# A change to a kernel

A Trainium2 kernel in raw Bass. Each change is traced through the code before it is run; then its result is given, and at the end why.

## The inputs

From the reference program:

~~~python
kernel_name = 'mk_seq_preln_d1_jaxref_r8_72a439'
_drawn_inputs = setup_inputs
def setup_inputs(seed: int=0):
    np.random.seed(seed)
    _w = jnp.asarray
    def _L0_attn_setup():
        import jax, jax.numpy as jnp
        import numpy as np
        B, N, D = (4, 512, 128)
        H, F = (16, 128)
        HD = D // H
        key = jax.random.key(seed)
        k1, k2, k3, k4, k5 = jax.random.split(key, 5)
        x = jax.random.normal(k1, (B, N, D), dtype=jnp.float32)
        W_qkv = jax.random.normal(k2, (3 * D, D), dtype=jnp.float32) * np.sqrt(2.0 / D)
        proj = jax.random.normal(k3, (H, HD, F), dtype=jnp.float32) / np.sqrt(HD)
        W_out = jax.random.normal(k4, (D, D), dtype=jnp.float32) * np.sqrt(2.0 / D)
        b_out = jnp.zeros((D,), dtype=jnp.float32)
        return {'x': x, 'W_qkv': W_qkv, 'proj': proj, 'W_out': W_out, 'b_out': b_out}
    _L0_attn_in = _L0_attn_setup()
    def _L0_ffn_setup():
        import jax, jax.numpy as jnp
        import numpy as np
        EMBED_DIM = 128
        HIDDEN_DIM = 512
        NUM_EXPERTS = 8
        TOP_K = 2
        key = jax.random.key(seed)
        ks = jax.random.split(key, 4)
        std1 = float(np.sqrt(2.0 / EMBED_DIM))
        std2 = float(np.sqrt(2.0 / HIDDEN_DIM))
        x = jax.random.normal(ks[0], (1, 256, EMBED_DIM), dtype=jnp.float32)
        w_router = jax.random.normal(ks[1], (EMBED_DIM, NUM_EXPERTS), dtype=jnp.float32) * 0.02
        w1 = jax.random.normal(ks[2], (NUM_EXPERTS, EMBED_DIM, HIDDEN_DIM), dtype=jnp.float32) * std1
        b1 = jnp.zeros((NUM_EXPERTS, HIDDEN_DIM), dtype=jnp.float32)
        w2 = jax.random.normal(ks[3], (NUM_EXPERTS, HIDDEN_DIM, EMBED_DIM), dtype=jnp.float32) * std2
        b2 = jnp.zeros((NUM_EXPERTS, EMBED_DIM), dtype=jnp.float32)
        return {'x': x, 'w_router': w_router, 'w1': w1, 'b1': b1, 'w2': w2, 'b2': b2}
    _L0_ffn_in = _L0_ffn_setup()
    _d = {'L0_attn_x': _L0_attn_in['x'], 'L0_attn_W_qkv': _L0_attn_in['W_qkv'], 'L0_attn_proj': _L0_attn_in['proj'], 'L0_attn_W_out': _L0_attn_in['W_out'], 'L0_attn_b_out': _L0_attn_in['b_out'], 'L0_ffn_w_router': _L0_ffn_in['w_router'], 'L0_ffn_w1': _L0_ffn_in['w1'], 'L0_ffn_b1': _L0_ffn_in['b1'], 'L0_ffn_w2': _L0_ffn_in['w2'], 'L0_ffn_b2': _L0_ffn_in['b2']}
    _x0 = _d['L0_attn_x']
    _d['L0_attn_x'] = jax.random.normal(jax.random.fold_in(jax.random.key(seed), 1), (8, 256, 128), dtype=_x0.dtype)
    del _x0
    return _d
def setup_inputs(seed=0):
    import zlib
    import numpy as np
    out = dict(_drawn_inputs(seed))
    spreads = {'L0_attn_b_out': (0.0, 0.1), 'L0_ffn_b1': (0.0, 0.377), 'L0_ffn_b2': (0.0, 0.378)}
    factors = {}
    for name, (base, spread) in spreads.items():
        noise = np.random.default_rng([zlib.crc32(name.encode()), seed]).standard_normal(out[name].shape)
        drawn = base * np.exp(spread * noise) if base else spread * noise
        out[name] = jnp.asarray(drawn.astype(out[name].dtype))
    for name, factor in factors.items():
        out[name] = (out[name] * factor).astype(out[name].dtype)
    return out
~~~

## The kernel

This version passes the check below. Parts that the changes do not touch are left out, as marked.

~~~python
import math
from contextlib import ExitStack
import concourse.bass as bass
from concourse import mybir
F32 = mybir.dt.float32
F32R = mybir.dt.float32r
BF16 = mybir.dt.bfloat16
U32 = mybir.dt.uint32
I32 = mybir.dt.int32
ALU = mybir.AluOpType
ACT = mybir.ActivationFunctionType
AX = mybir.AxisListType
P = 128
D = 128
B, N = 8, 256
T = B * N // P
TPB = N // P
H, HD, F = 16, 8, 128
G = 4
HG = H // G
KS = 97
U = 16
RING = 4
# ... lines 24 to 27 left out
E, HID = 8, 512
C = HID // P
# ... lines 30 to 32 left out
RT = 4
NR = T // RT
ROW = 130
# ... lines 36 to 41 stand in the diff
XS = 6
WS = 4
YS = 4
GS = 3
MS = 4
# ... lines 47 to 55 stand in the diff
            return ctx.enter_context(nc.sbuf_tensor(name, shape, dt))
        def ps(name, shape):
            return ctx.enter_context(nc.psum_tensor(name, shape, F32))
        def sem(name):
            return ctx.enter_context(nc.semaphore(name))
        ident_s = sb("ident_s", [P, P])
# ... lines 62 to 70 left out
        b2_s = sb("b2_s", [E, D])
        upper_s = sb("upper_s", [P, P])
        upper_b = sb("upper_b", [P, P], BF16)
        ones_b = sb("ones_b", [P, P], BF16)
        cv = sb("cv", [P, CV_COLS])
        dest_s = sb("dest_s", [P, 2, T], U32)
# ... lines 77 to 79 left out
        x_all = sb("x_all", [P, T, D])
# ... lines 81 to 85 left out
        v_all = sb("v_all", [P, T, D])
        v_z = sb("v_z", [P, 2, TPB, H, 2 * SLOT])
        stack = sb("stack", [P, 2, G, 2, N], F32R)
        exps = sb("exps", [P, RING, 512])
# ... lines 90 to 97 left out
        mv2 = sb("mv2", [P, TPB, 2])
        rstd2 = sb("rstd2", [P, TPB])
        xn2 = sb("xn2", [P, 2, 2, RT, ROW])
        xn2T = sb("xn2T", [D, 2, N])
        lmax = sb("lmax", [P, T])
        ls = sb("ls", [P, T, E])
        lexp = sb("lexp", [P, T, E])
        lsum = sb("lsum", [P, T])
# ... lines 106 to 110 left out
        mask = sb("mask", [P, T, E], BF16)
        run = sb("run", [P, NR, E], BF16)
        part = sb("part", [P, E])
        rank_s = sb("rank_s", [P, RT, E])
        prod = sb("prod", [P, RT, 2, E])
# ... lines 116 to 121 stand in the diff
        rowf = sb("rowf", [P, NB])
        rowi = sb("rowi", [P, NB], I32)
        ei = sb("ei", [P, NB], I32)
        tag = sb("tag", [P, MS, 2, 2])
        b1_blk = sb("b1_blk", [P, WS, C])
        endi = sb("endi", [P, E], I32)
        xn = feats[:, 0:2, :].rearrange("p k (j d) -> p k j d", d=D)
        proj_raw = feats[0:KS - 1, 4:8, :].rearrange("p a n -> p (a n)")
        xnT = exps[:, 0:2, :]
# ... lines 131 to 141 stand in the diff
        tag_u = tag[:].bitcast(U32)
        gate = of_spare(T * E).rearrange("p (t e) -> p t e", e=E)
        over = of_spare(E * E).rearrange("p (e j) -> p e j", e=E)
        past = of_spare(NB * E).rearrange("p (k e) -> p k e", e=E)
        pastn = of_spare(NB * E).rearrange("p (k e) -> p k e", e=E)
# ... lines 147 to 154 left out
        gel_lo = [lo_flat[:, 2 * GT * k:2 * GT * (k + 1)].rearrange("p (a n) -> p a n", n=GT) for k in range(GS)]
        x_hi = [hi_flat[:, 2 * GT * GS + BT * k:2 * GT * GS + BT * (k + 1)] for k in range(WS)]
# ... lines 157 to 163 stand in the diff
        def cvec_of(name):
            return cv[:, CV[name][0]:CV[name][1]]
        feat_ps = ps("feat_ps", [P, RING, 512])
        kv_ps = ps("kv_ps", [P, 512])
        at_ps = ps("at_ps", [P, 512])
        mix_ps = ps("mix_ps", [P, 512])
        x_ps = ps("x_ps", [P, 512])
        y_ps = [mix_ps[:].rearrange("p (j n) -> p j n", j=2), at_ps[:].rearrange("p (j n) -> p j n", j=2)]
# ... lines 172 to 177 stand in the diff
        projw_in = sem("projw_in")
# ... lines 179 to 205 left out
        atT_sb = sem("atT_sb")
# ... lines 207 to 214 left out
        y_back = [sem(f"y_back_{g}") for g in range(NG)]
# ... lines 216 to 222 left out
        l2_rstd = sem("l2_rstd")
        l2_xn = sem("l2_xn")
        xn2T_ps = sem("xn2T_ps")
        xn2T_sb = sem("xn2T_sb")
        logit_mm = sem("logit_mm")
        whi_done = sem("whi_done")
        wlo_done = sem("wlo_done")
# ... lines 230 to 236 left out
        rank_done = sem("rank_done")
        pos_done = sem("pos_done")
# ... lines 239 to 247 stand in the diff
        filled = sem("filled")
        gate_done = sem("gate_done")
        gateT_ps = sem("gateT_ps")
        gateT_sb = sem("gateT_sb")
        bias_mm = sem("bias_mm")
        bias_done = sem("bias_done")
        w1_in = [sem(f"w1_in_{s}") for s in range(WS)]
# ... lines 255 to 257 left out
        xlo_done = sem("xlo_done")
        hid_mm = sem("hid_mm")
        gelu_done = sem("gelu_done")
# ... lines 261 to 266 left out
        y_sent = [sem(f"y_sent_{s}") for s in range(YS)]
# ... lines 268 to 275 left out
        def _(sp):
# ... lines 277 to 308 left out
            for b in range(2, B):
# ... lines 310 to 312 left out
                stack_batch(b)
# ... lines 314 to 320 stand in the diff
                s = k % WS
                if k >= WS:
                    sp.wait_ge(hid_mm, C * (k - WS + 1))
                    sp.wait_ge(gelu_done, C * (k - WS + 1))
                e = sp.value_load(ei[0:1, k:k + 1], min_val=0, max_val=E - 1)
                sp.dma_start(w1_slot_f[s], w1_f[:, bass.ds(e, 1), :, :]).then_inc(w1_in[s], 16)
                sp.dma_start(b1_blk[:, s, :], b1_s[:, bass.ds(e, 1), :]).then_inc(w1_in[s], 16)
            def rows_of(k):
                s = k % XS
                if k >= XS:
                    sp.wait_ge(xT_mm, k - XS + 1)
                    sp.wait_ge(tag_done, k - XS + 1)
# ... lines 333 to 361 stand in the diff
                sp.dma_start(ov[:, g * per:(g + 1) * per, :], x_b[:, g * per:(g + 1) * per, :]).then_inc(stored, 16)
            sp.wait_ge(stored, 16 * NG)
        @block.gpsimd
        def _(pool):
# ... lines 366 to 389 left out
            def v_z_of(b):
                pool.wait_ge(v_done, b // 2 + 1)
                if b >= 2:
                    pool.wait_ge(feat_used, b * U - (2 * U - 8))
# ... lines 394 to 417 stand in the diff
                                   ALU.subtract).then_inc(wlo_done, 1)
                pool.tensor_tensor(w2[:, e, :, 1, :], w_raw[:, e % 2, 1, :].rearrange("p (c d) -> p c d", d=D),
                                   w2[:, e, :, 0, :].bitcast(F32), ALU.subtract).then_inc(wlo_done, 1)
            def send(r, c):
                t0, t1 = tiles_of(r)
                pool.wait_ge(gates_done, r + 1)
                pool.wait_ge(pos_done, r + 1)
                pool.wait_ge(dest_set, 4 * (r + 1))
                if c:
                    pool.wait_ge(xn2_twice, 2 * (r + 1))
                else:
                    pool.wait_ge(l2_xn, t1)
# ... lines 430 to 436 stand in the diff
                    norm_of(b - 2)
                if b + 1 < B:
                    v_z_of(b + 1)
                if b == 0:
                    pool.wait_ge(consts_in, 16 * CONSTS)
                    pool.wait_ge(ln_xn, T)
# ... lines 443 to 454 stand in the diff
            for k in range(NB):
                s = k % YS
                pool.wait_ge(tag_done, k + 1)
                for j in range(2):
                    pool.wait_ge(yout_done, 2 * k + j + 1)
                    pool.indirect_dma_start(out=y2, out_offset=bass.IndirectOffsetOnAxis(tag_u[:, k % MS, j, 0:1], 0),
                                            in_=y_out[s][:, j, :], in_offset=None, bounds_check=2 * T * P - 1,
                                            oob_is_err=False).then_inc(y_sent[s], 16)
        @block.vector
        def _(dve):
# ... lines 465 to 470 left out
            def norm_of(c):
                dve.wait_ge(ln_rstd, c + 1)
                if c >= 2:
                    dve.wait_ge(xnT_ps, c - 1)
                for j in range(TC):
                    t = c * TC + j
                    dve.tensor_scalar(xn[:, c % 2, j, :], x_all[:, t, :], mv[:, t, 0:1], rstd[:, t:t + 1],
                                      ALU.subtract, ALU.mult).then_inc(ln_xn, 1)
            def lo_of(c):
                dve.wait_ge(hi_done, c + 1)
                cs = slice(c * TC * P, (c + 1) * TC * P)
                dve.tensor_tensor(qk_lo[:, :, cs], feat_ps[:, 2 * (c % 2):2 * (c % 2) + 2, :],
# ... lines 483 to 488 stand in the diff
            stats_of(1)
            norm_of(0)
# ... lines 491 to 529 left out
            def link(ins):
                nonlocal steps
                steps += 1
                ins.then_inc(route, 1)
            def linked():
                dve.wait_ge(route, steps)
            def over_experts(a, n):
                return a.rearrange("p (t o) -> p t o", o=1).to_broadcast((P, n, E))
# ... lines 538 to 552 left out
            def top_index_of(r):
                t0, t1 = tiles_of(r)
                dve.wait_ge(topped, r + 1)
                for t in range(t0, t1):
                    ins = dve.max_index(topi[:, t, :], top8[:, t, :], ls[:, t, :])
                link(ins)
            def topf_of(r):
                t0, t1 = tiles_of(r)
                linked()
                link(dve.tensor_copy(topf[:, t0:t1, :], topi[:, t0:t1, 0:2]))
# ... lines 563 to 606 left out
            def rsum_of(r):
                t0, t1 = tiles_of(r)
                linked()
                link(dve.reciprocal(lsum[:, t0:t1], lsum[:, t0:t1]))
            def gates_of(r):
# ... lines 612 to 624 stand in the diff
                    if b * U + u >= FR:
# ... lines 626 to 641 left out
                    if b in (4, 6) and u in behind:
                        behind[u]((b - 4) // 2)
                    if b >= 1 and u == 15:
# ... lines 645 to 669 stand in the diff
            top_of(r)
            top_index_of(r)
            topf_of(r)
# ... lines 673 to 678 stand in the diff
            posu_of(r)
# ... lines 680 to 720 stand in the diff
                    dve.wait_ge(hid_mm, C * (k - WS + 1))
                dve.tensor_tensor(x_lo[k % WS], xT_ps[k % 2][:, 0:BT], x_hi[k % WS].bitcast(F32),
                                  ALU.subtract).then_inc(xlo_done, 1)
            def gel_hi_of(k):
                dve.wait_ge(gelu_done, C * k + 2)
# ... lines 726 to 761 left out
            y_of(NB - 2)
# ... lines 763 to 768 stand in the diff
                dve.tensor_tensor(x_g[:, g, :], y_in[:, g, 1, :], x_g[:, g, :], ALU.add).then_inc(res_done, 1)
        @block.scalar
        def _(act):
            def xnT_of(c):
# ... lines 773 to 775 left out
                act.copy(xnT[:, c % 2, :], xnT_bank(c)[:]).then_inc(xnT_sb, 1)
# ... lines 777 to 796 left out
            def atT_of(b):
                act.wait_ge(feat_used, b * U + U)
                act.copy(atT[:], at_ps[:]).then_inc(atT_sb, 1)
            def attnT_of(b):
                act.wait_ge(attnT_ps, b + 1)
                act.copy(attnT[:], at_ps[:, 0:N]).then_inc(attnT_sb, 1)
            def xn2T_of(b):
# ... lines 804 to 815 stand in the diff
                act.wait_ge(shifted, r + 1)
                act.activation(lexp[:, t0:t1, :], ls[:, t0:t1, :], ACT.Exp).then_inc(lexp_done, 1)
                act.wait_ge(topped, r + 1)
                act.activation(etop[:, t0:t1, :], top8[:, t0:t1, 0:2], ACT.Exp).then_inc(lexp_done, 1)
            act.wait_ge(pool_set, 6)
            for b in range(B):
                k = b % 2
                for u in range(U):
# ... lines 824 to 826 left out
                    if b == 0 and u == 1:
# ... lines 828 to 836 stand in the diff
                        if u == 2:
                            act.copy(w1[:, b, 0, :], w_raw[:, k, 0, :]).then_inc(whi_done, 1)
# ... lines 839 to 841 left out
                    if u == 11:
                        act.wait_ge(feat_used, b * U + 8)
                        act.copy(kvT[:], kv_ps[:, 0:2 * F]).then_inc(kvT_sb, 1)
                    if b >= 1 and u == 12:
                        attnT_of(b - 1)
                    if u == 13:
                        act.wait_ge(kvz_ps, b + 1)
                        src = kv_ps[:, 2 * F:4 * F].rearrange("p (s h l c) -> p l s h c", s=2, h=HG, l=2)
                        dst = kv_z[:].rearrange("p (s l h) c -> p l s h c", s=2, l=2)
# ... lines 851 to 858 stand in the diff
            attnT_of(B - 1)
            xn2T_of(B - 1)
# ... lines 861 to 869 stand in the diff
                    act.wait_ge(hid_mm, C * (k - WS + 1))
                act.copy(x_hi[k % WS], xT_ps[k % 2][:, 0:BT]).then_inc(xhi_done, 1)
            def y_hi_of(k):
# ... lines 873 to 875 left out
                if k >= YS:
                    act.wait_ge(yout_done, 2 * (k - YS + 1))
# ... lines 878 to 882 left out
            for k in range(NB):
                if k >= GS:
                    act.wait_ge(glo_done, 2 * (k - GS + 1))
                for c in range(C):
                    act.wait_ge(hid_mm, C * k + 2 * (c // 2) + 2)
                    half = slice((c % 2) * BT, (c % 2 + 1) * BT)
                    act.activation(gel[k % GS][:, c // 2, half], feat_ps[:, 2 * (k % 2) + c // 2, half],
                                   ACT.Gelu_apprx_tanh, bias=b1_blk[:, k % WS, c:c + 1]).then_inc(gelu_done, 1)
                if k + 2 < NB:
                    x_hi_of(k + 2)
                act.wait_ge(gelu_done, C * k + C)
                if k >= GS:
                    act.wait_ge(down_mm, k - GS + 1)
                act.copy(gel_hi[k % GS][:, 1, :], gel[k % GS][:, 1, :]).then_inc(ghi_act, 1)
                if k >= 2:
# ... lines 898 to 908 stand in the diff
            for _ in range(WARM_UP):
                pe.matmul(mix_ps[:], atT[:, 0:P], atT[:], start=True, stop=True)
# ... lines 911 to 981 left out
            def attnT_of(b):
                pe.wait_ge(attn_done, b + 1)
                for j in range(TPB):
                    mm = pe.transpose(at_ps[:, j * P:(j + 1) * P], attn[:, j, :], ident_s[:])
                mm.then_inc(attnT_ps, 1)
            def y_of(b):
                pe.wait_ge(attnT_sb, b + 1)
                for j in range(TPB):
                    mm = pe.matmul(mix_ps[:, j * D:(j + 1) * D], attnT[:, j * P:(j + 1) * P], woT_s[:],
                                   start=True, stop=True)
# ... lines 992 to 1001 stand in the diff
                pe.wait_ge(xn2T_sb, b + 1)
                for j in range(TPB):
                    mm = pe.matmul(logit_ps[:, b * TPB + j, :], xn2T[:, b % 2, j * P:(j + 1) * P], wr_s[:],
                                   start=True, stop=True)
                mm.then_inc(logit_mm, 1)
# ... lines 1007 to 1018 left out
            for b in range(B):
# ... lines 1020 to 1022 left out
                for u in range(U):
# ... lines 1024 to 1031 left out
                        v_of(CH - 1)
                    if b == 0 and u < 4:
# ... lines 1034 to 1040 stand in the diff
                    if u == 4:
                        pe.wait_ge(vz_done, b * 2 + 2)
                    if 4 <= u < 12:
                        kv_round(k, u - 4)
                    if b >= 1 and u == 7:
# ... lines 1046 to 1060 stand in the diff
                        for s in range(2):
                            mm = pe.transpose(kv_ps[:, (2 + s) * F:(3 + s) * F], kvT[:, s * F:(s + 1) * F], ident_s[:])
                        mm.then_inc(kvz_ps, 1)
# ... lines 1064 to 1069 left out
                        attn_round(0)
# ... lines 1071 to 1104 stand in the diff
                if k >= 2:
                    pe.wait_ge(xlo_done, k - 1)
                for j in range(2):
                    mm = pe.transpose(xT_ps[k % 2][:, j * P:(j + 1) * P], xgs[:, s, j, 0:D], ident_s[:])
                mm.then_inc(xT_mm, 1)
            def up(k):
                pe.wait_ge(w1_in[k % WS], 32 * (k // WS + 1))
# ... lines 1112 to 1119 stand in the diff
                    dst = feat_ps[:, 2 * (k % 2) + c // 2, (c % 2) * BT:(c % 2 + 1) * BT]
                    pe.matmul(dst, w[:, 0, lhs], x_hi[k % WS], start=True, stop=False)
                    pe.matmul(dst, w[:, 0, lhs], x_lo[k % WS], start=False, stop=False)
# ... lines 1123 to 1128 stand in the diff
                if k >= 2:
                    pe.wait_ge(yout_done, 2 * (k - 1))
                for j in range(2):
                    for c in range(C):
                        at = slice((c % 2) * BT + j * P, (c % 2) * BT + (j + 1) * P)
# ... lines 1134 to 1140 left out
            for k in range(NB):
# ... lines 1142 to 1144 left out
                if k >= 2:
# ... lines 1146 to 1151 stand in the diff
    import numpy as np
# ... lines 1153 to 1158 left out
    w1 = np.asarray(L0_ffn_w1)
# ... lines 1160 to 1169 stand in the diff
        "proj3": proj3.reshape(96, H * F),
        "woT": np.asarray(L0_attn_W_out).T.reshape(2, 2, HG, HD, D).transpose(0, 2, 1, 3, 4).reshape(D, D),
        "bout": np.tile(np.asarray(L0_attn_b_out).reshape(1, D), (P, 1)),
# ... lines 1173 to 1185 left out
    y2 = nc.dram_tensor("y2", (2 * T * P, D), F32, kind="Internal").ap()
# ... lines 1187 to 1190 left out
~~~

## The check

Each version is built for the chip and then run in the instruction-level simulator with its race detector on. The run must end, and the outputs must be finite and agree with the reference within bounds. A version can fail by a data race, a semaphore race, a deadlock, NaN or inf, wrong values, a read of memory that it has not written, or a refusal by the build. The simulator fills memory that was never written with NaN and refuses most reads of bytes that still belong to an earlier tile.

## Change 1, to the kernel above

~~~diff
--- before.py
+++ after.py
@@ -36,6 +36,8 @@
 BT = 256
 CAP = T * P + BT
 NB = 23
+EARLY = 5
+ER = 3
 TRASH = E * CAP
 XG_ROWS = TRASH + BT
 FAR = 1 << 20
@@ -47,9 +49,9 @@
 GT = 512
 TG = GT // P
 NG = T // TG
-CV = dict(expert=(0, E), base=(E, 2 * E), thr=(2 * E, 3 * E), one=(3 * E, 4 * E),
-          blk=(4 * E, 4 * E + NB), blkrow=(4 * E + NB, 4 * E + 2 * NB))
-CV_COLS = 4 * E + 2 * NB
+CV = dict(expert=(0, E), base=(E, 2 * E), thr=(2 * E, 3 * E), one=(3 * E, 4 * E), full=(4 * E, 5 * E),
+          following=(5 * E, 6 * E), blk=(6 * E, 6 * E + NB), blkrow=(6 * E + NB, 6 * E + 2 * NB))
+CV_COLS = 6 * E + 2 * NB
 def build(nc, x, wqkvT, proj3, woT, bout, wr, wcat, b1, b2, ident, upper, cvec, dest, xg, y2, out):
     with ExitStack() as ctx:
         def sb(name, shape, dt=F32):
@@ -116,6 +118,10 @@
         posf = sb("posf", [P, T, 2])
         posu = sb("posu", [P, T, 2], U32)
         nblk = sb("nblk", [P, E])
+        taken_upto = sb("taken_upto", [P, E + 1])
+        taken = sb("taken", [P, E + 1])
+        from_row = sb("from_row", [P, E])
+        first_row = sb("first_row", [P, 1])
         upto = sb("upto", [P, E])
         eblk = sb("eblk", [P, NB])
         first = sb("first", [P, NB])
@@ -131,11 +137,11 @@
         st_f = stack[:].bitcast(F32)
         w1_f = w1[:].bitcast(F32)
         spare = w_raw[:].rearrange("p a b n -> p (a b n)")
-        taken = [0]
+        given = [0]
         def of_spare(n):
-            taken[0] += n
-            assert taken[0] <= 4 * HID
-            return spare[:, taken[0] - n:taken[0]]
+            given[0] += n
+            assert given[0] <= 4 * HID
+            return spare[:, given[0] - n:given[0]]
         xgs = v_all[:].rearrange("p t d -> p (t d)")[:, 0:XS * 2 * ROW].rearrange("p (s j w) -> p s j w", s=XS, j=2)
         xgs_u = xgs.bitcast(U32)
         xn2_u = xn2[:].bitcast(U32)
@@ -157,7 +163,7 @@
         x_lo = [lo_flat[:, 2 * GT * GS + BT * k:2 * GT * GS + BT * (k + 1)] for k in range(WS)]
         y_sum = [exps[:, k, 0:BT].rearrange("p (j d) -> p j d", d=D) for k in range(YS)]
         y_out = [exps[:, k, BT:2 * BT].rearrange("p (j d) -> p j d", d=D) for k in range(YS)]
-        gate_T = exps[0:E]
+        gate_T = v_all[0:E].rearrange("e t d -> e (t d)").rearrange("e (g n) -> e g n", n=GT)
         y_in = feats[:].rearrange("p (g c) n -> p g c n", c=2)
         x_g = x_all[:].rearrange("p (g t) d -> p g (t d)", t=TG)
         x_b = x_all[:].rearrange("p (b j) d -> p b (j d)", j=TPB)
@@ -172,6 +178,7 @@
         logit_ps = x_ps[:, 0:T * E].rearrange("p (t e) -> p t e", e=E)
         xT_ps = [x_ps, kv_ps]
         rank_ps = x_ps[:, T * E:2 * T * E].rearrange("p (t e) -> p t e", e=E)
+        count_ps = [x_ps[:, 2 * T * E + E * i:2 * T * E + E * (i + 1)] for i in range(2)]
         consts_in = sem("consts_in")
         first_in = sem("first_in")
         ones_set = sem("ones_set")
@@ -239,9 +246,11 @@
         gates_done = sem("gates_done")
         run_done = sem("run_done")
         dest_set = sem("dest_set")
+        taken_set = sem("taken_set")
         xn2_twice = sem("xn2_twice")
-        sent = [sem("sent_first"), sem("sent_second")]
+        sent = [sem(f"sent_{r}") for r in range(NR)]
         count_mm = sem("count_mm")
+        counted = sem("counted")
         list_done = sem("list_done")
         ends_done = sem("ends_done")
         fill_set = sem("fill_set")
@@ -314,7 +323,7 @@
                 sp.wait_ge(wlo_done, 2 * (b - 1))
                 sp.dma_start(w_raw[:, b % 2, :, :], wcat[b]).then_inc(w_in[b % 2], 16)
             sp.wait_ge(feat_mm, B * U)
-            sp.wait_ge(ends_done, 1)
+            sp.wait_ge(list_done, 2)
             sp.wait_ge(wlo_done, 2 * E)
             sp.wait_ge(vz_done, 2 * B)
             def w1_of(k):
@@ -333,29 +342,35 @@
                 row = sp.value_load(rowi[0:1, k:k + 1], min_val=0, max_val=TRASH)
                 sp.dma_start(xgs[:, s, :, :], xg[bass.ds(row, BT), :].rearrange("(j p) w -> p j w", p=P)
                              ).then_inc(xg_in[s], 16)
+            w1_of(0)
+            w1_of(1)
+            for r in range(ER):
+                sp.wait_ge(sent[r], 32 * RT)
+            rows_of(0)
+            rows_of(1)
+            w1_of(2)
+            rows_of(2)
+            w1_of(3)
+            rows_of(3)
+            rows_of(4)
+            sp.wait_ge(ends_done, 1)
             for e in range(E):
                 row = sp.value_load(endi[0:1, e:e + 1], min_val=0, max_val=TRASH)
                 sp.dma_start(xg[bass.ds(row, BT), :].rearrange("(p j) w -> p j w", j=2), fill[:]).then_inc(filled, 16)
-            sp.wait_ge(list_done, 2)
-            for k in range(2):
-                w1_of(k)
-            sp.wait_ge(sent[0], 16 * T)
-            sp.wait_ge(sent[1], 16 * T)
+            sp.wait_ge(list_done, 4)
+            w1_of(4)
+            for r in range(ER, NR):
+                sp.wait_ge(sent[r], 32 * RT)
             sp.wait_ge(filled, 16 * (E + 1))
-            for k in range(2):
-                rows_of(k)
-            for k in range(2, WS):
-                w1_of(k)
-                rows_of(k)
-            for k in range(WS, NB):
+            for k in range(EARLY, NB):
                 rows_of(k)
                 w1_of(k)
             for s in range(YS):
                 sp.wait_ge(y_sent[s], 32 * ((NB - s + YS - 1) // YS))
-            yv = y2.rearrange("(c p t) d -> p c (t d)", c=2, p=P)
+            yv = y2.rearrange("(p g c t) d -> p g (c t d)", p=P, g=NG, c=2)
             ov = out.rearrange("(b p j) d -> p b (j d)", p=P, j=TPB)
-            for g in range(0, NG, 2):
-                sp.dma_start(y_in[:, g, :, :], yv[:, :, g * GT:(g + 1) * GT]).then_inc(y_back[g], 16)
+            for g in range(NG):
+                sp.dma_start(y_in[:, g, :, :].rearrange("p c n -> p (c n)"), yv[:, g, :]).then_inc(y_back[g], 16)
             for g in range(NG):
                 sp.wait_ge(res_done, g + 1)
                 per = TG // TPB
@@ -394,24 +409,30 @@
                 dst = v_z[:, b % 2, :, :, :].rearrange("p j (s l h) c -> p l (j s) h c", s=2, l=2)
                 for l in range(2):
                     pool.tensor_copy(dst[:, l, :, :, SLOT * l:SLOT * l + HD], v_src[:, b, l]).then_inc(vz_done, 1)
-            def norm_of(b):
+            def rstd2_of(b):
                 pool.wait_ge(l2_mv, 2 * b + 2)
                 pool.tensor_scalar(rstd2[:], mv2[:, :, 1], EPS, None, ALU.add).then_inc(l2_veps, 1)
                 pool.wait_ge(l2_veps, b + 1)
                 pool.tensor_tensor(rstd2[:], rstd2[:], half_neg[:, 0:TPB], ALU.pow).then_inc(l2_rstd, 1)
+            def dest_of(b):
+                k, at = b // 2 % 2, TPB * (b % 2)
+                if b >= 4:
+                    pool.wait_ge(sent[b // 2 - 2], 32 * RT)
+                for c in range(2):
+                    pool.tensor_copy(xn2_u[:, k, c, at:at + TPB, D], dest_s[:, c, b * TPB:(b + 1) * TPB]).then_inc(dest_set, 1)
+            def norm_of(b):
+                rstd2_of(b)
                 pool.wait_ge(l2_rstd, b + 1)
                 k, at = b // 2 % 2, TPB * (b % 2)
                 if b >= 4:
                     pool.wait_ge(xn2T_ps, b - 3)
                     pool.wait_ge(xn2_twice, b - 3)
-                    for c in range(2):
-                        pool.wait_ge(sent[c], 16 * RT * (b // 2 - 1))
+                    pool.wait_ge(sent[b // 2 - 2], 32 * RT)
                 for j in range(TPB):
                     t = b * TPB + j
                     pool.tensor_scalar(xn2[:, k, 0, at + j, 0:D], x_all[:, t, :], mv2[:, j, 0:1], rstd2[:, j:j + 1],
                                        ALU.subtract, ALU.mult).then_inc(l2_xn, 1)
-                for c in range(2):
-                    pool.tensor_copy(xn2_u[:, k, c, at:at + TPB, D], dest_s[:, c, b * TPB:(b + 1) * TPB]).then_inc(dest_set, 1)
+                dest_of(b)
             def w_lo_of(e):
                 pool.wait_ge(whi_done, 2 * e + 2)
                 pool.tensor_tensor(w1[:, e, 1, :], w_raw[:, e % 2, 0, :], w1_f[:, e, 0, :],
@@ -430,7 +451,7 @@
                 for t in range(t0, t1):
                     pool.indirect_dma_start(out=xg, out_offset=bass.IndirectOffsetOnAxis(posu[:, t, c:c + 1], 0),
                                             in_=xn2[:, r % 2, c, t - t0, :], in_offset=None, bounds_check=XG_ROWS - 1,
-                                            oob_is_err=False).then_inc(sent[c], 16)
+                                            oob_is_err=False).then_inc(sent[r], 16)
             v_z_of(0)
             for b in range(B):
                 if b >= 2:
@@ -443,12 +464,23 @@
                     pool.tensor_tensor(x_all[:], x_all[:],
                                        bout_s[:].rearrange("p (o d) -> p o d", o=1).to_broadcast((P, T, D)),
                                        ALU.add).then_inc(xb_done, 1)
-                if b >= 4:
-                    send((b - 4) // 2, b % 2)
-                w_lo_of(b)
-            norm_of(B - 2)
+                if b <= 4:
+                    w_lo_of(b)
+                if b == 5:
+                    send(0, 0)
+                    send(0, 1)
+                if b == 6:
+                    w_lo_of(5)
+                    w_lo_of(6)
+                if b == 7:
+                    w_lo_of(7)
+                    send(1, 0)
+                    send(1, 1)
+            rstd2_of(B - 2)
+            dest_of(B - 2)
             send(NR - 2, 0)
-            norm_of(B - 1)
+            rstd2_of(B - 1)
+            dest_of(B - 1)
             send(NR - 2, 1)
             send(NR - 1, 0)
             send(NR - 1, 1)
@@ -483,6 +515,8 @@
                                   qk_hi[:, :, cs].bitcast(F32), ALU.subtract).then_inc(lo_done, 1)
             dve.memset(atT[:], 0.0).then_inc(zeros_set, 1)
             dve.memset(ones_b[:], 1.0).then_inc(ones_done, 1)
+            dve.memset(taken_upto[:], 0.0)
+            dve.memset(taken[:], 0.0).then_inc(taken_set, 1)
             dve.wait_ge(x_in[0], 16)
             stats_of(0)
             dve.wait_ge(x_in[1], 16)
@@ -612,13 +646,73 @@
                 t0, t1 = tiles_of(r)
                 linked()
                 if r >= 2:
-                    for c in range(2):
-                        dve.wait_ge(sent[c], 16 * RT * (r - 1))
+                    dve.wait_ge(sent[r - 2], 32 * RT)
                 rs = lsum[:, t0:t1].rearrange("p (t o) -> p t o", o=1).to_broadcast((P, RT, 2))
                 dve.tensor_tensor(xn2[:, r % 2, :, :, D + 1].rearrange("p c t -> p t c"), etop[:, t0:t1, :], rs, ALU.mult).then_inc(gates_done, 1)
-            before = {11: lmax_of, 12: shift_of, 13: top_of, 14: top_index_of, 15: topf_of}
-            behind = {0: chosen_of, 1: mask_of, 2: run_of, 3: lsum_of, 4: rsum_of, 5: rank_of, 6: prod_of, 7: pos_of,
-                      8: posu_of, 9: gates_of}
+            def norm2_of(b):
+                dve.wait_ge(l2_rstd, b + 1)
+                k, at = b // 2 % 2, TPB * (b % 2)
+                dve.wait_ge(xn2T_ps, b - 3)
+                dve.wait_ge(xn2_twice, b - 3)
+                dve.wait_ge(sent[b // 2 - 2], 32 * RT)
+                for j in range(TPB):
+                    t = b * TPB + j
+                    dve.tensor_scalar(xn2[:, k, 0, at + j, 0:D], x_all[:, t, :], mv2[:, j, 0:1], rstd2[:, j:j + 1],
+                                      ALU.subtract, ALU.mult).then_inc(l2_xn, 1)
+            def blocks_of(full):
+                n = EARLY if full else NB - EARLY
+                at = 0 if full else EARLY
+                i = 0 if full else 1
+                dve.wait_ge(count_mm, i + 1)
+                cnt = count_ps[i]
+                over_e = cnt.rearrange("p (e o) -> p e o", o=1).to_broadcast((P, E, E))
+                steps_e = cvec_of("full" if full else "thr").rearrange("p (o j) -> p o j", o=1).to_broadcast((P, E, E))
+                dve.tensor_tensor(over, over_e, steps_e, ALU.is_ge if full else ALU.is_gt).then_inc(counted, 1)
+                if not full:
+                    dve.tensor_tensor(endi[:], cnt, cvec_of("base"), ALU.add).then_inc(ends_done, 1)
+                dve.wait_ge(counted, i + 1)
+                link(dve.tensor_reduce(nblk[:], over, AX.X, ALU.add))
+                linked()
+                if not full:
+                    dve.wait_ge(taken_set, 2)
+                    link(dve.tensor_tensor(nblk[:], nblk[:], taken[:, 0:E], ALU.subtract))
+                    linked()
+                link(dve.tensor_tensor_scan(upto[:], cvec_of("one"), nblk[:], 0.0, ALU.mult, ALU.add))
+                linked()
+                stop = upto[:].rearrange("p (o e) -> p o e", o=1).to_broadcast((P, n, E))
+                number = cvec_of("blk")[:, 0:n].rearrange("p (k o) -> p k o", o=1).to_broadcast((P, n, E))
+                link(dve.tensor_tensor(past[:, 0:n, :], stop, number, ALU.is_le))
+                if full:
+                    link(dve.scalar_tensor_tensor(out=from_row[:], in0=upto[:], scalar=-float(BT),
+                                                  in1=cvec_of("following"), op0=ALU.mult, op1=ALU.add))
+                else:
+                    link(dve.tensor_tensor(from_row[:], taken[:, 1:E + 1], upto[:], ALU.subtract))
+                    linked()
+                    link(dve.scalar_tensor_tensor(out=from_row[:], in0=from_row[:], scalar=float(BT),
+                                                  in1=cvec_of("following"), op0=ALU.mult, op1=ALU.add))
+                    link(dve.tensor_scalar(first_row[:], taken[:, 0:1], float(BT), None, ALU.mult))
+                linked()
+                link(dve.tensor_reduce(eblk[:, 0:n], past[:, 0:n, :], AX.X, ALU.add))
+                link(dve.tensor_tensor(pastn[:, 0:n, :], past[:, 0:n, :],
+                                       from_row[:].rearrange("p (o e) -> p o e", o=1).to_broadcast((P, n, E)), ALU.mult))
+                linked()
+                dve.tensor_scalar(ei[:, at:at + n], eblk[:, 0:n], float(E - 1), None, ALU.min).then_inc(list_done, 1)
+                link(dve.tensor_reduce(first[:, 0:n], pastn[:, 0:n, :], AX.X, ALU.max))
+                linked()
+                link(dve.scalar_tensor_tensor(out=rowf[:, 0:n], in0=first[:, 0:n],
+                                              scalar=0.0 if full else first_row[:, 0:1], in1=cvec_of("blkrow")[:, 0:n],
+                                              op0=ALU.max, op1=ALU.add))
+                linked()
+                dve.tensor_scalar(rowi[:, at:at + n], rowf[:, 0:n], float(TRASH), None, ALU.min).then_inc(list_done, 1)
+                if full:
+                    link(dve.tensor_scalar(taken_upto[:, 1:E + 1], upto[:], float(EARLY), None, ALU.min))
+                    linked()
+                    dve.wait_ge(taken_set, 1)
+                    dve.tensor_tensor(taken[:, 0:E], taken_upto[:, 1:E + 1], taken_upto[:, 0:E],
+                                      ALU.subtract).then_inc(taken_set, 1)
+            before = {13: lmax_of, 14: shift_of, 15: top_of}
+            behind = {0: top_index_of, 1: topf_of, 2: chosen_of, 3: mask_of, 4: run_of, 5: lsum_of, 6: rsum_of,
+                      9: rank_of, 10: prod_of, 11: pos_of, 12: posu_of, 13: gates_of}
             for b in range(B):
                 for u in range(U):
                     dve.wait_ge(exp_done, b * U + (u + 1))
@@ -645,25 +739,32 @@
                         if b == 1:
                             dve.wait_ge(xb_done, 1)
                         x1_of(b - 1)
+            r = NR - 2
+            top_index_of(r)
             l2_stats_of(B - 2)
+            topf_of(r)
             l2_mv_of(B - 2)
-            r = NR - 2
             chosen_of(r)
             mask_of(r)
             run_of(r)
             lsum_of(r)
             rsum_of(r)
             gates_of(r)
+            dve.wait_ge(count_mm, 1)
             rank_of(r)
             prod_of(r)
             pos_of(r)
             posu_of(r)
+            norm2_of(B - 2)
             den_of(B - 1)
             rden_of(B - 1)
             attn_of(B - 1)
+            dve.wait_ge(wlo_done, 2 * E)
+            blocks_of(True)
             x1_of(B - 1)
             l2_stats_of(B - 1)
             l2_mv_of(B - 1)
+            norm2_of(B - 1)
             r = NR - 1
             lmax_of(r)
             shift_of(r)
@@ -673,6 +774,7 @@
             chosen_of(r)
             mask_of(r)
             run_of(r)
+            dve.wait_ge(count_mm, 2)
             rank_of(r)
             prod_of(r)
             pos_of(r)
@@ -680,41 +782,10 @@
             lsum_of(r)
             rsum_of(r)
             gates_of(r)
-            dve.wait_ge(count_mm, 1)
-            dve.wait_ge(wlo_done, 2 * E)
-            cnt = mix_ps[:, 0:E]
-            thr = cvec_of("thr").rearrange("p (o j) -> p o j", o=1).to_broadcast((P, E, E))
-            link(dve.tensor_tensor(over, cnt.rearrange("p (e o) -> p e o", o=1).to_broadcast((P, E, E)), thr,
-                                   ALU.is_gt))
-            dve.tensor_tensor(endi[:], cnt, cvec_of("base"), ALU.add).then_inc(ends_done, 1)
+            blocks_of(False)
+            link(dve.tensor_tensor(gate, lexp[:], over_experts(lsum[:], T), ALU.mult))
             linked()
-            link(dve.tensor_reduce(nblk[:], over, AX.X, ALU.add))
-            linked()
-            link(dve.tensor_tensor_scan(upto[:], cvec_of("one"), nblk[:], 0.0, ALU.mult, ALU.add))
-            linked()
-            stop = upto[:].rearrange("p (o e) -> p o e", o=1).to_broadcast((P, NB, E))
-            number = cvec_of("blk").rearrange("p (k o) -> p k o", o=1).to_broadcast((P, NB, E))
-            link(dve.tensor_tensor(past, stop, number, ALU.is_le))
-            linked()
-            link(dve.tensor_reduce(eblk[:], past, AX.X, ALU.add))
-            link(dve.tensor_tensor(pastn, past, stop, ALU.mult))
-            linked()
-            dve.tensor_scalar(ei[:], eblk[:], float(E - 1), None, ALU.min).then_inc(list_done, 1)
-            link(dve.tensor_reduce(first[:], pastn, AX.X, ALU.max))
-            linked()
-            link(dve.scalar_tensor_tensor(out=rowf[:], in0=first[:], scalar=-float(BT), in1=cvec_of("blkrow"),
-                                          op0=ALU.mult, op1=ALU.add))
-            linked()
-            link(dve.scalar_tensor_tensor(out=rowf[:], in0=eblk[:], scalar=float(CAP), in1=rowf[:], op0=ALU.mult,
-                                          op1=ALU.add))
-            linked()
-            dve.tensor_scalar(rowi[:], rowf[:], float(TRASH), None, ALU.min).then_inc(list_done, 1)
-            link(dve.tensor_tensor(gate[:], lexp[:], over_experts(lsum[:], T), ALU.mult))
-            linked()
-            dve.tensor_tensor(gate[:], gate[:], mask[:], ALU.mult).then_inc(gate_done, 1)
-            for g in range(NG):
-                dve.wait_ge(bias_mm, g + 1)
-                dve.tensor_tensor(x_g[:, g, :], feat_ps[:, g, :], x_g[:, g, :], ALU.add).then_inc(bias_done, 1)
+            dve.tensor_tensor(gate, gate, mask[:], ALU.mult).then_inc(gate_done, 1)
             def x_lo_of(k):
                 dve.wait_ge(xhi_done, k + 1)
                 if k >= WS:
@@ -763,6 +834,10 @@
             tag_of(NB - 1)
             y_of(NB - 1)
             for g in range(NG):
+                dve.wait_ge(bias_mm, g + 1)
+                dve.tensor_tensor(x_g[:, g, :], feat_ps[:, g, :], x_g[:, g, :], ALU.add).then_inc(bias_done, 1)
+            for g in range(NG):
+                dve.wait_ge(bias_done, g + 1)
                 dve.wait_ge(y_back[g], 16)
                 dve.tensor_tensor(x_g[:, g, :], y_in[:, g, 0, :], x_g[:, g, :], ALU.add).then_inc(pair_done, 1)
                 dve.wait_ge(pair_done, g + 1)
@@ -804,12 +879,12 @@
                 act.wait_ge(xn2T_ps, b + 1)
                 if b >= 2:
                     act.wait_ge(logit_mm, b - 1)
-                act.copy(xn2T[:, b % 2, :], x_ps[:, N:2 * N]).then_inc(xn2T_sb, 1)
+                act.copy(xn2T[:, b % 2, :], at_ps[:, N:2 * N]).then_inc(xn2T_sb, 1)
             def xn2_twice_of(b):
                 k, at = b // 2 % 2, TPB * (b % 2)
                 act.wait_ge(l2_xn, 2 * b + 2)
                 if b >= 4:
-                    act.wait_ge(sent[1], 16 * RT * (b // 2 - 1))
+                    act.wait_ge(sent[b // 2 - 2], 32 * RT)
                 act.copy(xn2[:, k, 1, at:at + TPB, 0:D], xn2[:, k, 0, at:at + TPB, 0:D]).then_inc(xn2_twice, 1)
             def lexp_of(r):
                 t0, t1 = tiles_of(r)
@@ -828,9 +903,9 @@
                         v_of(CH - 1)
                     if b >= 1 and u == 5:
                         atT_of(b - 1)
-                    if b >= 2 and u == 8:
+                    if b >= 2 and u == (8 if b % 2 else 10):
                         xn2T_of(b - 2)
-                    if b >= 2 and u == 9:
+                    if b >= 2 and u == (9 if b % 2 else 14):
                         xn2_twice_of(b - 2)
                     if u in (2, 3):
                         act.wait_ge(w_in[k], (b // 2) * 16 + 16)
@@ -851,8 +926,9 @@
                         for l in range(2):
                             cp = act.copy(dst[:, l, :, :, SLOT * l:SLOT * l + SLOT], src[:, l])
                         cp.then_inc(kvz_sb, 1)
-                    if b in (3, 5, 7) and u == 15:
-                        lexp_of((b - 3) // 2)
+                    if b in (4, 6) and u == 3:
+                        lexp_of((b - 4) // 2)
+            lexp_of(NR - 2)
             atT_of(B - 1)
             xn2T_of(B - 2)
             xn2_twice_of(B - 2)
@@ -861,9 +937,6 @@
             xn2_twice_of(B - 1)
             lexp_of(NR - 1)
             act.activation(warm[:], half_neg[:, 0:1], ACT.Gelu_apprx_tanh)
-            for g in range(NG):
-                act.wait_ge(gateT_ps, g + 1)
-                act.copy(gate_T[:, g, :], (kv_ps, at_ps)[g % 2][0:E, :]).then_inc(gateT_sb, 1)
             def x_hi_of(k):
                 act.wait_ge(xT_mm, k + 1)
                 if k >= WS:
@@ -898,11 +971,10 @@
                     y_hi_of(k - 2)
             y_hi_of(NB - 2)
             y_hi_of(NB - 1)
-            for s in range(YS):
-                act.wait_ge(y_sent[s], 32 * ((NB - s + YS - 1) // YS))
-            yv = y2.rearrange("(c p t) d -> p c (t d)", c=2, p=P)
-            for g in range(1, NG, 2):
-                act.dma_start(y_in[:, g, :, :], yv[:, :, g * GT:(g + 1) * GT]).then_inc(y_back[g], 16)
+            act.wait_ge(tag_done, NB)
+            for g in range(NG):
+                act.wait_ge(gateT_ps, g + 1)
+                act.copy(gate_T[:, g, :], xT_ps[g % 2][0:E, :]).then_inc(gateT_sb, 1)
         @block.tensor
         def _(pe):
             pe.wait_ge(zeros_set, 1)
@@ -992,10 +1064,9 @@
                 mm.then_inc(y_mm, 1)
             def xn2T_of(b):
                 pe.wait_ge(l2_xn, b * 2 + 2)
-                if b:
-                    pe.wait_ge(xn2T_sb, b)
+                pe.wait_ge(atT_sb, b + 2 if b < B - 1 else B)
                 for j in range(TPB):
-                    mm = pe.transpose(x_ps[:, N + j * P:N + (j + 1) * P], xn2[:, b // 2 % 2, 0, TPB * (b % 2) + j, 0:D],
+                    mm = pe.transpose(at_ps[:, N + j * P:N + (j + 1) * P], xn2[:, b // 2 % 2, 0, TPB * (b % 2) + j, 0:D],
                                       ident_s[:])
                 mm.then_inc(xn2T_ps, 1)
             def logits_of(b):
@@ -1034,7 +1105,7 @@
                         keep_busy((2, 2, 1, 1)[u])
                     if b >= 1 and u in (2, 3, 4):
                         attn_round(u - 1)
-                    if b in (4, 6) and u == 3:
+                    if b in (4, 6) and u == 8:
                         if b == 4:
                             pe.wait_ge(ones_done, 2)
                         ranks_of((b - 4) // 2)
@@ -1046,15 +1117,17 @@
                         if b >= 2:
                             pe.wait_ge(x1_done, b - 1)
                         atok_of(b - 1)
-                    if b >= 2 and u == 8:
+                    if b >= 2 and u == (8 if b % 2 else 10):
+                        xn2T_of(b - 2)
+                    if b >= 2 and u == (12 if b % 2 else 14):
                         if b in (4, 6):
                             pe.wait_ge(rank_done, (b - 4) // 2 + 1)
-                        xn2T_of(b - 2)
-                    if b >= 2 and u == 10:
                         if b == 2:
                             pe.wait_ge(consts_in, 16 * CONSTS)
                         logits_of(b - 2)
                     if b >= 1 and u == 11:
+                        if b >= 2:
+                            pe.wait_ge(xn2T_sb, b - 1)
                         attnT_of(b - 1)
                     if u == 13:
                         pe.wait_ge(kvT_sb, b + 1)
@@ -1071,34 +1144,28 @@
             pe.wait_ge(feat_done, B * U)
             for g in (1, 2, 3):
                 attn_round(g)
+            def counts_of(r, i):
+                pe.wait_ge(run_done, r + 1)
+                pe.matmul(count_ps[i], ones_b[:], run[:, r, :], start=True, stop=True).then_inc(count_mm, 1)
             ranks_of(NR - 2)
+            counts_of(NR - 2, 0)
             pe.wait_ge(x1_done, B - 1)
             atok_of(B - 1)
+            xn2T_of(B - 2)
             pe.wait_ge(rank_done, NR - 1)
-            xn2T_of(B - 2)
+            pe.wait_ge(counted, 1)
             logits_of(B - 2)
+            pe.wait_ge(xn2T_sb, B - 1)
             attnT_of(B - 1)
             y_of(B - 1)
             xn2T_of(B - 1)
             logits_of(B - 1)
             ranks_of(NR - 1)
-            pe.wait_ge(run_done, NR)
+            counts_of(NR - 1, 1)
+            pe.wait_ge(rank_done, NR)
+            pe.wait_ge(counted, 2)
+            pe.wait_ge(ends_done, 1)
             pe.wait_ge(x1_done, B)
-            pe.matmul(mix_ps[:, 0:E], ones_b[:], run[:, NR - 1, :], start=True, stop=True).then_inc(count_mm, 1)
-            pe.wait_ge(gate_done, 1)
-            for g in range(NG):
-                if g >= 2:
-                    pe.wait_ge(gateT_sb, g - 1)
-                for t in range(TG):
-                    mm = pe.transpose((kv_ps, at_ps)[g % 2][0:E, t * P:(t + 1) * P], gate[:, g * TG + t, :], ident_s[:])
-                mm.then_inc(gateT_ps, 1)
-            for g in range(NG):
-                pe.wait_ge(gateT_sb, g + 1)
-                for t in range(TG):
-                    mm = pe.matmul(feat_ps[:, g, t * P:(t + 1) * P], gate_T[:, g, t * P:(t + 1) * P], b2_s[:],
-                                   start=True, stop=True)
-                mm.then_inc(bias_mm, 1)
-            pe.wait_ge(list_done, 2)
             def x_of(k):
                 s = k % XS
                 pe.wait_ge(xg_in[s], 16 * (k // XS + 1))
@@ -1112,8 +1179,6 @@
                 pe.wait_ge(xlo_done, k + 1)
                 if k >= 2:
                     pe.wait_ge(gelu_done, C * (k - 1))
-                else:
-                    pe.wait_ge(bias_done, 2 * k + 2)
                 w = w1_slot[k % WS]
                 for c in range(C):
                     lhs = slice(c * P, (c + 1) * P)
@@ -1123,6 +1188,7 @@
                     mm = pe.matmul(dst, w[:, 1, lhs], x_hi[k % WS], start=False, stop=True)
                     mm.then_inc(hid_mm, 1)
             def down(k):
+                pe.wait_ge(list_done, 2 if k < EARLY else 4)
                 e = pe.value_load(ei[0:1, k:k + 1], min_val=0, max_val=E - 1)
                 pe.wait_ge(ghi_dve, k + 1)
                 pe.wait_ge(glo_done, 2 * k + 2)
@@ -1146,6 +1212,21 @@
                     down(k - 2)
             down(NB - 2)
             down(NB - 1)
+            pe.wait_ge(gate_done, 1)
+            pe.wait_ge(xlo_done, NB)
+            for g in range(NG):
+                if g >= 2:
+                    pe.wait_ge(gateT_sb, g - 1)
+                for t in range(TG):
+                    mm = pe.transpose(xT_ps[g % 2][0:E, t * P:(t + 1) * P], gate[:, g * TG + t, :], ident_s[:])
+                mm.then_inc(gateT_ps, 1)
+            pe.wait_ge(gelu_done, C * NB)
+            for g in range(NG):
+                pe.wait_ge(gateT_sb, g + 1)
+                for t in range(TG):
+                    mm = pe.matmul(feat_ps[:, g, t * P:(t + 1) * P], gate_T[:, g, t * P:(t + 1) * P], b2_s[:],
+                                   start=True, stop=True)
+                mm.then_inc(bias_mm, 1)
 _OUT = (B, N, D)
 def kernel(L0_attn_x, L0_attn_W_qkv, L0_attn_proj, L0_attn_W_out, L0_attn_b_out, L0_ffn_w_router,
            L0_ffn_w1, L0_ffn_b1, L0_ffn_w2, L0_ffn_b2):
@@ -1160,10 +1241,11 @@
     w2 = np.asarray(L0_ffn_w2).reshape(E, C, P, D).transpose(0, 2, 1, 3).reshape(E, P, C * D)
     cvec = np.zeros((P, CV_COLS), np.float32)
     for name, row in (("expert", np.arange(E)), ("base", CAP * np.arange(E)), ("thr", BT * np.arange(E)),
-                      ("one", np.ones(E)), ("blk", np.arange(NB)), ("blkrow", BT * np.arange(NB))):
+                      ("one", np.ones(E)), ("full", BT * (np.arange(E) + 1)), ("following", CAP * (np.arange(E) + 1)), ("blk", np.arange(NB)), ("blkrow", BT * np.arange(NB))):
         cvec[:, CV[name][0]:CV[name][1]] = row
-    dest = (T * np.arange(P)[:, None, None] + np.arange(T)[None, None, :]
-            + T * P * np.arange(2)[None, :, None]).astype(np.uint32)
+    t = np.arange(T)
+    dest = (2 * T * np.arange(P)[:, None, None] + (t // TG * 2 * TG + t % TG)[None, None, :]
+            + TG * np.arange(2)[None, :, None]).astype(np.uint32)
     arrays = {
         "x": np.asarray(L0_attn_x).reshape(T * P, D),
         "wqkvT": np.asarray(L0_attn_W_qkv).T,
~~~

### Trace

1. The diff, hunk by hunk.
- Constants `EARLY = 5`, `ER = 3`; `CV` gains `full` and `following`.
- New SBUF tiles `taken_upto`, `taken`, `from_row`, `first_row`; the Python list `taken` becomes `given`.
- `gate_T` moves from `exps` to `v_all`; `count_ps` is columns 256..271 of `x_ps`.
- Semaphores: `taken_set` and `counted` are new; `sent` goes from one per choice to one per round.
- SP loads weights of four blocks and rows of five after round 2, fills later, and reads back all of `y2`.
- Pool: `rstd2_of`/`dest_of` are split out and sends reordered; DVE normalises batches 6 and 7 (`norm2_of`).
- DVE: `blocks_of(True)` and `blocks_of(False)` replace the single block list; the bias add moves to the end.
- ACT and PE: `xn2T` moves from `x_ps` to `at_ps[:, N:2N]`, slots in the u loop shift, and bias transposes and matmuls move after the last `down`.
- Host: `cvec` and `dest` follow.

2. Are five full blocks certain after three rounds? T = 16, RT = 4, NR = 4. Three rounds give 3·4·128·2 = 3072 rows. The sum of floor(c/256) over 8 experts is at least (3072 − 8·255)/256 = 4.03, so at least 5. `EARLY` is the guaranteed minimum, and no early block points at trash.

3. Early row arithmetic. `from_row` = 2304(e+1) − 256·upto[e], and the row is the max over passed experts plus 256k. For expert 2 with upto[1] = 3 and k = 4 this is 4608 − 768 + 1024 = 4608 + 256, block 1 of expert 2. The max picks the last passed expert only if `from_row` rises: each step is 2304 − 256·nblk, and nblk ≤ 8, so at least 256. With nothing passed, max(0, 0.0) gives expert 0's base. Closed.

4. Late row arithmetic. `nblk` is the ceiling count minus `taken[:, 0:E]`. `from_row` = 256(taken[e+1] − upto[e]) + 2304(e+1), and `first_row` = 256·taken[0] covers expert 0. Could `first_row` win wrongly for expert 1? from_row[0] is at least 2304 + 256·taken[0] − 2048, which exceeds it. Steps are 2304 + 256·taken[e+2] − 256·nblk[e+1] > 0. All passed gives at least 8·2304, clipped to `TRASH`. `taken[:, E]` is the memset zero. Total blocks are at most 16 + 7 = 23, so 18 late ones suffice.

5. Who orders `taken` and `taken_upto`? The two memsets are consecutive on DVE, and `taken_set` rises on the second. The later write of `taken_upto[:, 1:E+1]` is linked, then `taken_set >= 1`, then the subtraction raises it to 2; the late call waits for 2. Column 0 is read many linked instructions after its memset. `first_row` and `from_row` are linked before use.

6. Does an early read of `xg` meet round 3's sends? SP waits `list_done` 2 and `sent[r]` at 32·RT = 128 for r = 0..2, which is 8 DMAs of 16 each. Round 3 positions come after the counts through round 2, so they lie above every full block. Fills start at the final count, also above. The early reads, late sends and fills use disjoint rows; fills beside sends existed already with different rows. From block 5 on, `sent[3]` and `filled` are awaited. The dense order by round rests on the cumulative `run`, whose body is left out; its last slice served as the total before.

7. `sent` and slots of `xn2`. Round r uses slot r%2. Pool `norm_of(4)` in trip 6 waits `sent[0]`, whose sends were issued in trip 5. `norm2_of(6)` waits `sent[1]`, sent in trip 7. `gates_of(2)` waits `sent[0]` and `gates_of(3)` waits `sent[1]`. All waits on `sent` are for the full 128, so no partial sum decides anything.

8. Can the tail deadlock? Pool `rstd2_of(6)` waits `l2_mv` 14, from DVE early in its tail. DVE then finishes round 2's gates and positions before `norm2_of(6)`, which waits `l2_rstd` 7. Pool `send(2, 0)` needs `gates_done` 3, `pos_done` 3, `dest_set` 12 and `l2_xn` 12, all earlier. PE's `counted >= 1` follows `atok_of(7)`, which DVE's `attn_of(7)` needs, and `blocks_of(True)` comes after that. `wlo_done` 16 comes from Pool's trip 7 before its sends. No cycle.

9. `w_lo_of(5)` is delayed to Pool trip 6. SP's load for b = 7 waits `wlo_done` 12, met there; that trip needs `norm_of(4)` and `v_z_of(7)`, neither of which needs weight 7. `w_lo_of(6)` needs ACT's trip 6 copies, whose load waits 10, met in trip 4. Closed.

10. `l2_xn` now has two incrementers. Pool gives 12, DVE the other 4. DVE waits for `l2_rstd` 7, from a Pool instruction after `norm_of(5)`; the Trainium skill states strict FIFO for Vector and per-core FIFO for GpSimd, with an instruction complete only when all eight cores are. Could Pool overwrite `rstd2` under `norm2_of(6)`? `rstd2_of(7)` waits `l2_mv` 16, which DVE issues after it. `l2_mv_of`'s own waits are left out.

11. `at_ps` sharing. `xn2T_of(b)` waits `atT_sb` b+2, so the accumulator has been copied. The new `pe.wait_ge(xn2T_sb, b - 1)` stands before `attnT_of(b-1)`, so ACT's read does not meet PE's write in that bank. In the tail `xn2T_sb >= B - 1` does it, and `y_of(7)` waits `attnT_sb` before `xn2T_of(7)`. The new slots u = 8 or 10 fall between attention rounds (u ≤ 4) and `attnT` (u = 11).

12. `x_ps` bank. The Trainium skill says two engines in one bank and quadrant collide even at other columns. PE writes ranks then counts; DVE waits `count_mm` before `rank_of` both times. PE's next logits wait `rank_done` 3 and `counted` 1. Before block transposes PE waits `rank_done` 4, `counted` 2 and `ends_done` 1, covering both late count reads. In the loop `ranks_of` is at u = 8, DVE's `rank_of` at 9, and even logits at 14 wait `rank_done`. DVE's `lmax`/`shift` at 13, 14 follow odd logits at 12. Closed.

13. Start of the expert phase without the bias stage. `mix_ps` was last read by `x1_of(7)`: `x1_done` B is awaited. `at_ps` was last read for `xn2T`, awaited in `logits_of(7)`. `feat_ps` is covered by `feat_done` B·U. `down(k)` waits `list_done` 2 or 4 before reading `ei`. `w1_of(4)` waits block 0's `gelu_done`; blocks 0 to 3 are already loaded, so PE can reach it.

14. The late bias. `gate_T` overwrites `xgs` on partitions 0..7: ACT waits `tag_done` NB, and `gateT_ps` follows all PE transposes of `xgs`. PE waits `xlo_done` NB before reusing `xT_ps`, and `gelu_done` C·NB before `feat_ps`. `gate` sits in `w_raw` through the expert phase; the `of_spare` counter keeps it apart from `over`, `past`, `pastn`, and weight loads ended with `wlo_done` 16. The aliases in the lines left out cannot be checked. DVE waits `bias_mm`, then `bias_done`, before adding `y_in`.

15. `y2` layout: the host sends (p, t, c) to 32p + 8(t//4) + 4c + t%4; the view `(p g c t) d` reads the same. `y_in[:, g]` is 1024 contiguous values on both sides. SP waits every `y_sent` first.

16. Nothing found fails. The riskiest access is the early read of `xg` beside round 3's sends, closed by the full-block test `ALU.is_ge` against `full` with the waits on `sent[0..2]`. Remaining doubt is in unseen aliases and waits. The forecast is a pass.

Verdict before the run: it passes the check (chance of passing: 80 in 100).

### Result

The version passed the check. It also gave the right result on a Trainium2 chip.

## Why change 1 passed

A near version failed with a semaphore race:

~~~text
SemaphoreRace: Pool (I-1537) increments semaphore 175:sent_first from 192 to 208 and is not ordered after SP (I-249)'s wait for it >= 192, which can be met by Pool (I-1497) (incremented it to 144), Pool (I-1500) (incremented it to 160), Pool (I-1503) (incremented it to 176), Pool (I-1506) (incremented it to 192) and also by Pool (I-1500) (incremented it to 160), Pool (I-1503) (incremented it to 176), Pool (I-1506) (incremented it to 192) and this update: on hardware the wait may pass after either.
~~~

From that version to this one (the hunks that bear on the fault; 6 others are left out):

~~~diff
--- before.py
+++ after.py
@@ -39,5 +39,4 @@
 EARLY = 5
 ER = 3
-SURE = ER * RT
 TRASH = E * CAP
 XG_ROWS = TRASH + BT
@@ -250,5 +249,5 @@
         taken_set = sem("taken_set")
         xn2_twice = sem("xn2_twice")
-        sent = [sem("sent_first"), sem("sent_second")]
+        sent = [sem(f"sent_{r}") for r in range(NR)]
         count_mm = sem("count_mm")
         counted = sem("counted")
@@ -346,6 +345,6 @@
             w1_of(0)
             w1_of(1)
-            for c in range(2):
-                sp.wait_ge(sent[c], 16 * SURE)
+            for r in range(ER):
+                sp.wait_ge(sent[r], 32 * RT)
             rows_of(0)
             rows_of(1)
@@ -455,5 +452,5 @@
                     pool.indirect_dma_start(out=xg, out_offset=bass.IndirectOffsetOnAxis(posu[:, t, c:c + 1], 0),
                                             in_=xn2[:, r % 2, c, t - t0, :], in_offset=None, bounds_check=XG_ROWS - 1,
-                                            oob_is_err=False).then_inc(sent[c], 16)
+                                            oob_is_err=False).then_inc(sent[r], 16)
             v_z_of(0)
             for b in range(B):
~~~

The easiest place to break was SP's early read of `xg`. `rows_of(0)` to `rows_of(4)` start while round 3's scatters may still be issued. Each round has its own semaphore: `.then_inc(sent[r], 16)` over 2·RT = 8 DMAs gives 128, and `sp.wait_ge(sent[r], 32 * RT)` asks for all 128. No later round touches it, so only the full round can meet the wait.

The near version counted per choice and waited `16 * SURE` = 16·12 = 192 on `sent_first`. Round 3's first-choice sends add to the same semaphore, and nothing orders them after SP's wait or after the increments that it counts. The message names I-1537, taking it from 192 to 208 (the thirteenth increment of 16 at four per round, so a send of round 3). It lists two sets that can meet the wait: I-1497, I-1500, I-1503 and I-1506, or the last three with I-1537. The rule comes from the message and agrees with the Trainium skill's DMA page, which asks for one semaphore per in-flight slot: a later DMA's early increments can fill the count before an earlier one has landed.

In the kernel before the change, SP waited `16 * T` = 256 on each semaphore, the whole total, so no further send existed.

The five early blocks are full by count: (3072 − 8·255)/256 > 4. The simulator and the chip both passed this version.

The trace in hindsight. Step 7 decided it: "All waits on `sent` are for the full 128". Step 6 ties this to the early read.

Step 4 is false in "256·taken[e+2] − 256·nblk[e+1]" under its own definition of `nblk`: the step is 2304 + 256·(taken[e+2] − taken[e+1] − nblk[e+1]). It stays positive, since taken plus `nblk` is a ceiling of at most 8.

Step 11 is false in "attention rounds (u ≤ 4)": `attn_round(0)` is printed after the `u == 13` block, its condition left out, and the tail's `for g in (1, 2, 3):` leaves round 0 of the last batch to that batch's own trip, whose `kv_round` calls run at u = 4 to 11.

Steps 6 (the body of `run`), 10 (waits of `l2_mv_of`), 12 (which trips run `before`) and 14 (aliases) rested partly on left-out lines. The run settles that these broke nothing in this version.

To carry over. When a change starts waiting for only part of a DMA series, check whether later DMAs of that series can increment the same semaphore while ordered neither after the wait nor after the increments that it counts; a semaphore per group, awaited at its full total, removes that.
